# A change to a kernel

A Trainium2 kernel in raw Bass. Each change is traced through the code before it is run; then its result is given, and at the end why.

## The inputs

The reference program's inputs, by name, type and shape:

~~~text
x: float32 [3125, 64]
src: int32 [103125]
dst: int32 [103125]
edge_type_500: int32 [103125]
edge_type_8: int32 [103125]
edge_weight: float32 [103125]
L0_gnn_edge_W: float32 [3, 129, 64]
L0_gnn_edge_b: float32 [3, 64]
L0_gnn_node_W: float32 [3, 128, 64]
L0_gnn_node_b: float32 [3, 64]
L1_gnn_W_enc: float32 [64, 64]
L1_gnn_b_enc: float32 [64]
L1_gnn_W_rel: float32 [8, 64, 64]
L1_gnn_W_self: float32 [64, 64]
L1_gnn_bias: float32 [64]
L2_gnn_W1l: float32 [64, 64]
L2_gnn_b1: float32 [64]
L2_gnn_W1r: float32 [64, 64]
L2_gnn_W2l: float32 [64, 64]
L2_gnn_b2: float32 [64]
L2_gnn_W2r: float32 [64, 64]
L3_gnn_relation_embed: float32 [500, 64]
L3_gnn_ln_gamma: float32 [2, 64]
L3_gnn_ln_beta: float32 [2, 64]
L3_gnn_W_h: float32 [2, 64, 128]
L3_gnn_W_t: float32 [2, 64, 128]
L3_gnn_W_r: float32 [2, 64, 128]
L3_gnn_att_h: float32 [2, 2, 64]
L3_gnn_att_t: float32 [2, 2, 64]
L3_gnn_att_r: float32 [2, 2, 64]
L3_gnn_W_o: float32 [2, 128, 64]
~~~

## The kernel

This version passes the check below. Parts that the changes do not touch are left out, as marked.

~~~python
import numpy as np
import concourse.bass as bass
from concourse import mybir
from contextlib import ExitStack
FP32, BF16, FP16 = mybir.dt.float32, mybir.dt.bfloat16, mybir.dt.float16
I32, I16, U32 = mybir.dt.int32, mybir.dt.int16, mybir.dt.uint32
ALU = mybir.AluOpType
ACT = mybir.ActivationFunctionType
AX = mybir.AxisListType
ds = bass.ds
P = 128
D = 64
NODES = 3125
EDGES = 103125
BLK = -(-NODES // P)
ROWS = -(-EDGES // P)
RTILES = -(-ROWS // P)
TAIL = EDGES - (ROWS - 1) * P
GRP = 13
STEPS = ROWS // GRP
QUARTERS = 375
CHUNKS = 4 * QUARTERS
assert CHUNKS >= (EDGES + BLK * BLK * (P - 1)) // P + 3 * BLK and GRP * STEPS == ROWS
KT = -(-CHUNKS // P)
NONE = 255
BIG = 3.0e38
# ... lines 27 to 35 stand in the diff
        self.h, self.at = handle, 0
def after(eng, sem, value, apart=False):
    if not isinstance(value, int):
        eng.wait_ge(sem.h, value)
        if apart or eng.engine == mybir.EngineType.Pool:
            eng.nop(nofuse=True)
    elif value > 0:
        eng.wait_ge(sem.h, value)
class Program:
    def __init__(self, nc, ctx, ins, out):
        self.nc, self.ctx, self.ins, self.out = nc, ctx, ins, out
        self.sems = {}
        self.names = {}
    def sb(self, name, shape, dt, ctx=None):
        self.names[name] = n = self.names.get(name, 0) + 1
        return (ctx or self.ctx).enter_context(self.nc.sbuf_tensor(f"{name}_{n}", shape, dt))
    def ps(self, name, shape, ctx, dt=FP32):
# ... lines 53 to 62 left out
def chain(eng, sem, ops):
    for op in ops:
        op().then_inc(sem.h, 1)
        sem.at += 1
        eng.wait_ge(sem.h, sem.at)
def constants(p):
# ... lines 69 to 74 left out
    p.upper = p.sb("upper", [P, P], FP32)
    p.ones = p.sb("ones", [P, P], FP32)
    p.onesb = p.sb("onesb", [P, 2], BF16)
    made, ready = p.sem("iotas"), p.sem("dve")
    with p.block() as block:
        @block.gpsimd
        def _(eng):
            eng.iota(p.row[:], [[1, P]], base=0, channel_multiplier=0,
                     allow_small_or_imprecise_dtypes=True).then_inc(made.h, 1)
            eng.iota(p.col[:], [[P, 8]], base=0, channel_multiplier=1,
                     allow_small_or_imprecise_dtypes=True).then_inc(made.h, 1)
            made.at += 2
        @block.vector
        def _(eng):
            eng.wait_ge(made.h, 2)
# ... lines 90 to 100 left out
def load_edges(p, s):
    nc, ins = p.nc, p.ins
    ctx = ExitStack()
    with ctx:
        raw = p.sb("raw", [P, 4, RTILES, P], I32, ctx)
        part = p.sb("part", [P, 6, RTILES, P], I32, ctx)
# ... lines 107 to 113 left out
        full = RTILES - 1
        last = ROWS - 1 - full * P
        with p.block() as block:
            @block.gpsimd
            def _(eng):
                eng.memset(raw[:, 0:2, full, :], 31 * P).then_inc(filled.h, 1)
                eng.memset(raw[:, 2:4, full, :], 0).then_inc(filled.h, 1)
                eng.memset(frow[:, 3, full, :], 0.0).then_inc(filled.h, 1)
                filled.at += 3
            @block.sync
            def _(eng):
                eng.wait_ge(filled.h, f0 + 3)
                for i, a in enumerate(srcs + [ins["edge_weight"]]):
# ... lines 127 to 131 left out
                    eng.dma_start(to[last:last + 1, full, 0:TAIL],
                                  a[(ROWS - 1) * P:EDGES].unsqueeze(0)).then_inc(loaded.h, 16)
# ... lines 134 to 175 left out
            def _(eng):
                for i in range(7):
                    for j in range(RTILES):
# ... lines 179 to 183 left out
                        eng.copy(to, turned[:, n % 2, 0:k]).then_inc(got.h, 1)
# ... lines 185 to 189 left out
def count_buckets(p, s):
    nc = p.nc
    ctx = ExitStack()
    with ctx:
# ... lines 194 to 198 left out
        with p.block() as block:
            @block.vector
            def _(eng):
                eng.memset(s.before[:, 0, :], 0.0)
                def step(g, h):
                    after(eng, pe, p0 + g - 1 if not (isinstance(g, int) and g < 2) else 0)
                    one_hot_columns(eng, so[:, h], s.edge_cols[:, 0, ds(g * GRP, GRP)], p).then_inc(v.h, 1)
                    one_hot_columns(eng, do_[:, h], s.edge_cols[:, 1, ds(g * GRP, GRP)], p).then_inc(v.h, 1)
# ... lines 207 to 213 left out
                for b in range(BLK):
                    h = s.before[:, 1:ROWS + 1, b]
                    eng.tensor_tensor_scan(h, s.ones_row[:], h, 0.0, ALU.mult, ALU.add).then_inc(v.h, 1)
# ... lines 217 to 219 left out
            def _(eng):
                def step(g, h):
                    after(eng, v, v0 + 2 * g + 2)
                    after(eng, act, a0 + g - 1 if not (isinstance(g, int) and g < 2) else 0)
                    for c in range(GRP):
                        mm = eng.matmul(counts[h][0:BLK, c * BLK:(c + 1) * BLK], so[:, h, c, :],
                                        do_[:, h, c, :], start=True, stop=True)
                    mm.then_inc(pe.h, 1)
# ... lines 228 to 246 left out
    ctx = ExitStack()
# ... lines 248 to 263 left out
        v, pe, ld, pool = p.sem("dve"), p.sem("pe"), p.sem("loaded"), p.sem("pool")
# ... lines 265 to 335 left out
def relation_scores(p, s):
    nc, ins = p.nc, p.ins
    ctx = ExitStack()
    W = HEADS * D
    with ctx:
# ... lines 341 to 348 left out
        v, pe, ld, act = p.sem("dve"), p.sem("pe"), p.sem("loaded"), p.sem("act")
        v0, p0, l0, a0 = v.at, pe.at, ld.at, act.at
        last = RELS_BIG - (RB - 1) * P
        with p.block() as block:
# ... lines 353 to 365 left out
            def _(eng):
                eng.wait_ge(ld.h, l0 + 64)
                for j in range(RB):
                    mm = eng.transpose(ps[:, j * P:(j + 1) * P], rel[:, j, :], p.ident[:])
                mm.then_inc(pe.h, 1)
                eng.wait_ge(v.h, v0 + 2)
                for j in range(RB):
                    for l in range(LAYERS):
                        mm = eng.matmul(po[:, j, l * W:(l + 1) * W], relT[0:D, j, :], wr[:, l, :],
                                        start=True, stop=True)
                mm.then_inc(pe.h, 1)
# ... lines 377 to 405 left out
def sort_edges(p, s):
    nc = p.nc
    ctx = ExitStack()
    GE = GRP * P
    with ctx:
# ... lines 411 to 432 left out
        hot, lookd, ready = p.sem("sort_hot"), p.sem("sort_found"), p.sem("sort_ready")
# ... lines 434 to 436 left out
        L, S = p.sem("dve_sort"), STEPS
        with p.block() as block:
# ... lines 439 to 460 left out
            def _(eng):
# ... lines 462 to 469 left out
                def step(g, h, first):
# ... lines 471 to 480 left out
                    one_hot_columns(eng, dox[:, h], s.edge_cols[:, 1, ds(g * GRP, GRP)], p).then_inc(hot.h, 1)
# ... lines 482 to 500 left out
                    eng.tensor_reduce(recs[:, h, :, 4:8],
                                      relg[h][:, 0:GRP * 12].rearrange("p (c i r) -> p c r i", i=3, r=4),
                                      AX.X, ALU.add).then_inc(ready.h, 1)
                body(eng, step)
            @block.tensor
            def _(eng):
                def step(g, h, first):
# ... lines 508 to 510 left out
                    for c in range(GRP):
# ... lines 512 to 514 left out
                        for t in range(RB):
                            mm = eng.matmul(relg[h][:, c * 12:(c + 1) * 12], tyT[:, h, t, c * P:(c + 1) * P],
                                            s.rel_parts[:, t].rearrange("p i r -> p (i r)"),
                                            start=(t == 0), stop=(t == RB - 1))
                    mm.then_inc(lookd.h, 1)
# ... lines 520 to 529 left out
                body(eng, step)
                for h in range(2):
                    eng.wait_ge(sent[h].h, 16 * GRP * S // 2)
def load_sorted(p, s):
    nc = p.nc
    ctx = ExitStack()
    with ctx:
        mixed = p.sb("mixed", [P, CHUNKS], FP32, ctx)
        rows = p.sb("rows", [P, 3, KT, P], FP16, ctx)
        parts = p.sb("ew_parts", [P, 3, CHUNKS], FP32, ctx)
# ... lines 540 to 545 stand in the diff
        with p.block() as block:
            @block.sync
            def _(eng):
                eng.dma_start(s.e[:].rearrange("p k r -> p (k r)"),
                              s.sorted_d[0:P * CHUNKS, :].rearrange("(p k) r -> p (k r)", p=P)
                              ).then_inc(ld.h, 16)
                for i in range(2):
                    eng.dma_start(blocks[:, i], s.blocks_d[i, 0:CHUNKS].partition_broadcast(P)).then_inc(ld.h, 16)
                eng.wait_ge(act.h, a0 + 3 * KT)
                full = KT - 1
                for i in range(3):
                    to = s.pos_rows[i]
                    eng.dma_start(to[0:full * P * P].rearrange("(j p e) -> p j e", p=P, e=P),
                                  rows[:, i, 0:full, :]).then_inc(ld.h, 16)
                    n = CHUNKS - full * P
                    eng.dma_start(to[full * P * P:CHUNKS * P].rearrange("(p e) -> p e", e=P),
                                  rows[0:n, i, full, :]).then_inc(ld.h, 16)
                eng.wait_ge(act.h, a0 + 6 * KT)
# ... lines 564 to 572 stand in the diff
            def _(eng):
                eng.wait_ge(ld.h, l0 + 48)
                chain(eng, v, [lambda: eng.scalar_tensor_tensor(
                    mixed[:], s.e[:, :, 2], float(P), s.e[:, :, 0], ALU.mult, ALU.add)])
                chain(eng, v, [
                    lambda: eng.tensor_copy(near[:], s.e[:, :, 3]),
                    lambda: eng.tensor_copy(parts[:, 0], near[:]),
                    lambda: eng.tensor_tensor(parts[:, 2], s.e[:, :, 3], near[:], ALU.subtract),
                    lambda: eng.tensor_copy(near[:], parts[:, 2]),
                    lambda: eng.tensor_copy(parts[:, 1], near[:]),
# ... lines 583 to 597 stand in the diff
                for i in range(6):
                    for j in range(KT):
                        n = i * KT + j
                        k = min(P, CHUNKS - j * P)
                        of = (parts[:, i - 3, j * P:j * P + k] if i > 2 else mixed[:, j * P:j * P + k] if i == 2
                              else s.e[:, j * P:j * P + k, i])
                        after(eng, act, a0 + n - 1 if n >= 2 else 0)
                        eng.transpose(ps[0:k, n % 2, 0:P], of, p.ident[:]).then_inc(pe.h, 1)
                        pe.at += 1
            @block.scalar
            def _(eng):
                for i in range(6):
                    for j in range(KT):
                        n = i * KT + j
                        k = min(P, CHUNKS - j * P)
# ... lines 613 to 616 left out
GB = 5
def linear(p, s, of, K, layers, setup=None):
    nc = p.nc
    ctx = ExitStack()
    with ctx:
# ... lines 622 to 627 left out
        G, NL = BLK // GB, len(layers)
        NO = len(op)
        with p.block() as block:
            @block.gpsimd
            def _(eng):
                def step(g):
                    if not isinstance(g, int):
                        after(eng, pe, g + p0)
                    eng.tensor_copy(held[:], of[:, ds(g * GB, GB), :]).then_inc(pool.h, 1)
# ... lines 637 to 641 left out
            def _(eng):
                with eng.Fori(0, G) as g:
                    after(eng, pool, g + (q0 + 1))
                    for b in range(GB):
                        mm = eng.transpose(tp[:, b * P:(b + 1) * P], held[:, b, :], p.ident[:])
                    mm.then_inc(pe.h, 1)
                    after(eng, v, g + (v0 + 1))
                    for n, (w, bias, N, func, out) in enumerate(layers):
                        if n >= NO:
                            after(eng, act, g * NL + (a0 + n - NO + 1))
                        for b in range(GB):
                            mm = eng.matmul(op[n % NO][:, b * N:(b + 1) * N], turned[0:K, b * P:(b + 1) * P],
                                            w, start=True, stop=bias is None)
                            if bias is not None:
                                mm = eng.matmul(op[n % NO][:, b * N:(b + 1) * N], p.ones[0:1, :], bias,
                                                start=False, stop=True)
                        mm.then_inc(mm_done.h, 1)
# ... lines 659 to 676 left out
def fetch(p, pairs):
    ld = p.sem("loaded")
    with p.block() as block:
        @block.sync
        def _(eng):
            for to, of in pairs:
                eng.dma_start(to, of).then_inc(ld.h, 16)
                ld.at += 16
            eng.wait_ge(ld.h, ld.at)
def on_vector(p, ops):
    v = p.sem("dve")
    with p.block() as block:
        @block.vector
        def _(eng):
            chain(eng, v, [lambda op=op: op(eng) for op in ops])
def split_stage(p, x, parts):
    on_vector(p, [
        lambda e: e.tensor_copy(parts[0], x),
        lambda e: e.tensor_tensor(x, x, parts[0], ALU.subtract),
        lambda e: e.tensor_copy(parts[1], x),
        lambda e: e.tensor_tensor(parts[2], x, parts[1], ALU.subtract)])
def layernorm(p, x, out, tmp, gamma=None, beta=None):
    ctx = ExitStack()
# ... lines 700 to 737 left out
def load_words(p, eng, table, t, count):
    of = p.ctl[32 * table:32 * table + 1, ds(t * CTL, count * CTL)]
    _, words = p.nc.values_load_multi_w_load_instructions(
        of, [eng.engine], min_val=0, max_val=WORD,
        skip_runtime_bounds_check_because="the table is computed here from block numbers that are clamped to 0..24")
    return words
def dst_at(words, q, most):
    return (words[0] % LOW if q == 0 else words[q]).with_bounds(min_val=0, max_val=most)
def src_at(words, most):
    return (words[0] >> 16).with_bounds(min_val=0, max_val=most)
def edge_pass(p, s, rows, cols, field, hot_dt, table, banks, hot_parts, gather, scatter, G_shape,
              vector=None, scalar=None, finish=None, pool=None, free_when_made=False, H=2, turn_dt=BF16, extra=None):
    nc = p.nc
    ctx = ExitStack()
    NR, NH = len(rows), len(hot_parts)
    ND = NR + (1 if extra else 0)
    with ctx:
        idx = p.sb("idx", [P, 4, NR, 4 * P], FP16, ctx)
        hotT = p.sb("hotT", [P, 2, NH, 4 * P], turn_dt, ctx)
        hot = p.sb("hot", [P, 2, 4, P], hot_dt, ctx)
# ... lines 758 to 760 left out
        if banks:
            acc = p.ps("acc", [P, banks * 512], ctx)
        G = G_shape(ctx)
        idx_in = [p.sem(f"positions_{c}") for c in range(4)]
        turned, hots = p.sem("gather_hot"), p.sem("scatter_hot")
        gathered, taken, made, scattered = (p.sem(x) for x in ("gathered", "taken", "made", "scattered"))
# ... lines 767 to 776 left out
        def scatter_positions(eng, t, c, field):
            eng.tensor_copy(place[:, c % 2].unsqueeze(2), s.e[:, ds(t * 4, 4), field:field + 1]).then_inc(placed.h, 1)
            later(eng, placed, pl0, t + 1)
        env = dict(scatter_positions=scatter_positions, placed=placed, place=place, idx=idx, hotT=hotT, hot=hot, acc=acc if banks else None, G=G, later=later,
                   gathered=gathered, taken=taken, made=made, scattered=scattered, hots=hots,
                   g0=g0, t0=t0, m0=m0, sc0=sc0, h0=h0)
        with p.block() as block:
            @block.sync
            def _(eng):
                def step(t, c):
# ... lines 787 to 791 left out
                    if extra:
                        if not isinstance(t, int) or t >= 4:
                            later(eng, gathered, g0, t * H - 3 * H)
                        eng.dma_start(extra[0][0:EW, c], extra[1][:, ds(t * (4 * P), 4 * P)]).then_inc(idx_in[c].h, 16)
# ... lines 796 to 851 left out
            def _(eng):
                for b in range(banks):
                    eng.matmul(acc[:, b * 512:(b + 1) * 512], s.zeros[:, 0:P], s.zeros[:], start=True, stop=True,
                               skip_group_check=True)
                def step(t, c, held, gathers=True, scatters=True):
# ... lines 857 to 865 left out
                    for h in range(H):
                        if gathers:
                            later(eng, made if free_when_made else taken, m0 if free_when_made else t0,
                                  t * H + h - H + 1)
                            gather(eng, c, h, at, env).then_inc(gathered.h, 1)
                        if scatters:
                            later(eng, made, m0, t * H + h - H + 1)
                            scatter(eng, c, h, was, env).then_inc(scattered.h, 1)
# ... lines 874 to 877 left out
                with eng.Fori(1, Q // 4) as i:
                    held = None
                    for c in range(4):
                        held = step(i * 4 + c, c, held, scatters=scatter is not None)
                held = None
                for t in range(Q // 4 * 4, Q):
                    held = step(t, t % 4, held, scatters=scatter is not None)
                if scatter is not None:
                    step(Q, Q % 4, held, gathers=False)
                    scattered.at += pairs
                gathered.at += pairs
        placed.at += Q
        if not free_when_made:
            taken.at += pairs
        if scatter is not None:
            made.at += pairs
def gnn_layer(p, s, l, degrees):
# ... lines 895 to 921 stand in the diff
                j = (2 * c + h) % 4
                env["later"](eng, env["made"], env["m0"], t * 2 + h - 3)
                env["later"](eng, env["gathered"], env["g0"], t * 2 + h + 1)
                eng.tensor_reduce(sums[:, j], env["G"][h][:, 0:6 * D].rearrange("p (k q f) -> p k f q", q=3, f=D),
                                  AX.X, ALU.add).then_inc(env["taken"].h, 1)
        def scalar(eng, t, c, env):
            for h in range(2):
# ... lines 929 to 963 stand in the diff
            for h in range(2):
# ... lines 965 to 996 stand in the diff
            for h in range(2):
# ... lines 998 to 1006 stand in the diff
    ctx = ExitStack()
    with ctx:
        sums = p.sb("sums", [P, 2, 4, HEADS], FP32, ctx)
        offs = p.sb("offs", [P, 2, 4, P], FP32, ctx)
        same = p.sb("same", [P, 2, 4, P], FP32, ctx)
        steps, topped, offset, sames = (p.sem(x) for x in ("score_steps", "topped", "offset", "same"))
        sd0, to0, of0, sa0 = steps.at, topped.at, offset.at, sames.at
        def gather(eng, c, h, at, env):
            for k in range(2):
                q = 2 * h + k
                for side in range(2):
                    mm = eng.matmul(env["G"][h][:, k * 6:(k + 1) * 6], env["hotT"][:, c % 2, side, q * P:(q + 1) * P],
                                    s.small[side][:, ds(dst_at(at, q, 24 * SMALL) if side else src_at(at, 24 * SMALL), 6)], start=(side == 0), stop=(side == 1))
            return mm
        def pool(eng, t, c, env):
# ... lines 1022 to 1027 left out
            eng.tensor_scalar(offs[:, c % 2], same[:, c % 2], BIG, -BIG, ALU.mult, ALU.add).then_inc(offset.h, 1)
        def vector(eng, t, c, env):
            o = c % 2
            for h in range(2):
                env["later"](eng, env["gathered"], env["g0"], t * 2 + h + 1)
                eng.tensor_reduce(sums[:, o, 2 * h:2 * h + 2], env["G"][h][:, 0:12].rearrange(
                    "p (k i r) -> p k r i", i=3, r=HEADS), AX.X, ALU.add).then_inc(env["taken"].h, 1)
            env["later"](eng, env["taken"], env["t0"], t * 2 + 2)
            eng.tensor_tensor(sums[:, o], sums[:, o], s.e[:, ds(t * 4, 4), 4 + 2 * l:6 + 2 * l],
                              ALU.add).then_inc(steps.h, 1)
            env["later"](eng, steps, sd0, t * 2 + 1)
            eng.scalar_tensor_tensor(sums[:, o], sums[:, o], 0.01, sums[:, o], ALU.mult, ALU.max).then_inc(steps.h, 1)
            env["later"](eng, steps, sd0, t * 2 + 2)
            eng.tensor_copy(s.score[:, ds(t * 4, 4), :], sums[:, o])
            words = load_words(p, eng, 3, t, 1)
            env["later"](eng, offset, of0, t + 1)
            for q in range(4):
                at = src_at(words, 24 * SMALL) * (P // SMALL)
                for h in range(HEADS):
# ... lines 1047 to 1049 left out
                    eng.scalar_tensor_tensor(best, offs[:, o, q], sums[:, o, q, h:h + 1], best,
                                             ALU.add, ALU.max).then_inc(topped.h, 1)
        edge_pass(p, s, [s.pos_rows[0], s.pos_rows[1]], None, None, BF16, 3, 0,
                  [(0, 0), (1, 0)], gather, None, lambda c: [p.ps("G", [P, 512], c) for _ in range(2)],
# ... lines 1054 to 1058 left out
def reduce_tops(p, s):
    ctx = ExitStack()
    with ctx:
# ... lines 1062 to 1065 left out
        with p.block() as block:
            @block.gpsimd
            def _(eng):
                def step(b):
                    if not isinstance(b, int):
                        after(eng, pe, b + p0)
                    for h in range(HEADS):
                        eng.tensor_copy(held[:, h, :], s.top[h][:, ds(b * P, P)]).then_inc(pool.h, 1)
# ... lines 1074 to 1078 left out
            def _(eng):
                with eng.Fori(0, BLK) as b:
                    after(eng, pool, b * HEADS + (q0 + HEADS))
                    for h in range(HEADS):
                        mm = eng.transpose(ps[:, 0, h * P:(h + 1) * P], held[:, h, :], p.ident[:])
                    mm.then_inc(pe.h, 1)
# ... lines 1085 to 1094 left out
def exp_pass(p, s):
    ctx = ExitStack()
    with ctx:
        sums = p.sb("sums", [P, 4, 2, HEADS], FP32, ctx)
        less = p.sb("less", [P, 4, 2, HEADS], FP32, ctx)
        msgs = p.sb("msgs", [P, 4, 2, HEADS], FP32, ctx)
        lessed = p.sem("lessed")
        le0 = lessed.at
        def gather(eng, c, h, at, env):
            for k in range(2):
                q = 2 * h + k
                mm = eng.matmul(env["G"][h][:, k * 6:(k + 1) * 6], env["hotT"][:, c % 2, 0, q * P:(q + 1) * P],
                                s.small[0][:, ds(src_at(at, 24 * SMALL), 6)], start=True, stop=True)
            return mm
        def scatter(eng, c, h, at, env):
            j = (2 * (c - 1) + h) % 4
            for k in range(2):
                q = 2 * h + k
                mm = eng.matmul(env["acc"][:, ds(src_at(at, 24 * SMALL), HEADS)], env["hot"][:, (c - 1) % 2, q, :], msgs[:, j, k, :],
                                start=False, stop=False, skip_group_check=True)
            return mm
        def vector(eng, t, c, env):
            for h in range(2):
                j = (2 * c + h) % 4
                env["later"](eng, env["gathered"], env["g0"], t * 2 + h + 1)
                eng.tensor_reduce(sums[:, j], env["G"][h][:, 0:12].rearrange(
                    "p (k i r) -> p k r i", i=3, r=HEADS), AX.X, ALU.add).then_inc(env["taken"].h, 1)
# ... lines 1122 to 1125 left out
        def scalar(eng, t, c, env):
            for h in range(2):
# ... lines 1128 to 1131 left out
                eng.activation(msgs[:, j], less[:, j], ACT.Exp).then_inc(env["made"].h, 1)
        def finish(eng, env):
            act = p.sem("act")
            eng.copy(s.z[:], env["acc"][:, 0:BLK * SMALL].rearrange("p (b i) -> p b i", i=SMALL)[:, :, 0:HEADS]).then_inc(act.h, 1)
            act.at += 1
        edge_pass(p, s, [s.pos_rows[0]], None, 0, FP32, 3, 1, [(0, 0)],
                  gather, scatter, lambda c: [p.ps("G", [P, 512], c) for _ in range(2)], vector, scalar,
                  {"scalar": finish})
        lessed.at += 2 * QUARTERS
def spread_pass(p, s, out):
    ctx = ExitStack()
    table = out.rearrange("p b f -> p (b f)")
    W = HEADS * D
    Q = QUARTERS
    with ctx:
        idx = p.sb("idx", [P, 4, 4 * P], FP16, ctx)
        hotT = p.sb("hotT", [P, 2, 4 * P], FP32, ctx)
        hot = p.sb("hot", [P, 2, 4, P], FP32, ctx)
        place = p.sb("place", [P, 2, 4], FP32, ctx)
        share = p.sb("share", [P, 2, 4 * HEADS], FP32, ctx)
        msgs = p.sb("msgs", [P, 2, 4, W], FP32, ctx)
        acc = p.sb("acc", [P, BLK * W], FP32, ctx)
        G = [[p.ps("G", [P, 512], ctx) for _ in range(2)] for _ in range(2)]
        S = [p.ps("S", [P, 512], ctx) for _ in range(2)]
# ... lines 1156 to 1158 left out
        made = [p.sem("made_a"), p.sem("made_b")]
# ... lines 1160 to 1168 left out
        with p.block() as block:
# ... lines 1170 to 1180 left out
            def _(eng):
                def step(t, c):
                    reach(eng, hots, h0, t - 1)
                    eng.tensor_copy(place[:, c % 2].unsqueeze(2), s.e[:, ds(t * 4, 4), 0:1]).then_inc(placed.h, 1)
# ... lines 1185 to 1192 left out
            def _(eng):
                def gather_hot(t, c):
# ... lines 1195 to 1199 left out
                    eng.tensor_scalar(hotT[:, c % 2], idx[:, c], p.col[:, 0:1], None, ALU.is_equal).then_inc(turned.h, 1)
                def fold(t, c):
# ... lines 1202 to 1205 left out
                    eng.tensor_tensor(to, S[c % 2][:, 0:W], to, ALU.add).then_inc(folded.h, 1)
                def step(t, c):
# ... lines 1208 to 1218 left out
                    eng.tensor_tensor(msgs[:, c % 2, 0:2].rearrange("p q (r f) -> p (q r) f", f=D),
                                      G[c % 2][0][:, 0:2 * W].rearrange("p (k f) -> p k f", f=D),
                                      share[:, c % 2, 0:2 * HEADS].unsqueeze(2).to_broadcast([P, 2 * HEADS, D]),
                                      ALU.mult).then_inc(made[0].h, 1)
                eng.memset(acc[:], 0.0).then_inc(folded.h, 1)
# ... lines 1224 to 1240 left out
            def _(eng):
                def step(t, c):
# ... lines 1243 to 1249 left out
                    op.then_inc(made[1].h, 1)
# ... lines 1251 to 1253 left out
            def _(eng):
                def gather(t, c, at):
                    reach(eng, turned, tu0, t + 1)
                    for b in range(2):
                        reach(eng, made[b], m0[b], t - 1)
                        for k in range(2):
                            q = 2 * b + k
                            mm = eng.matmul(G[c % 2][b][:, k * W:(k + 1) * W], hotT[:, c % 2, q * P:(q + 1) * P],
                                            table[:, ds(dst_at(at, q, 24 * W), W)], start=True, stop=True)
                        mm.then_inc(gathered[b].h, 1)
                def scatter(t, c):
                    reach(eng, hots, h0, t + 1)
                    reach(eng, folded, f0, t)
                    for q in range(4):
                        if q % 2 == 0:
                            reach(eng, made[q // 2], m0[q // 2], t + 1)
                        mm = eng.matmul(S[c % 2][:, 0:W], hot[:, c % 2, q, :], msgs[:, c % 2, q, :],
                                        start=(q == 0), stop=(q == 3))
                    mm.then_inc(scattered.h, 1)
                def step(t, c):
                    gather(t, c, load_words(p, eng, 2, t, 1))
                    if not isinstance(t, int) or t > 0:
                        scatter(t - 1, c - 1)
                quarters(eng, step)
                scatter(Q - 1, Q - 1)
                scattered.at += Q
                for b in range(2):
                    gathered[b].at += Q
def message_net(p, s):
# ... lines 1283 to 1289 stand in the diff
        bsd = p.sb("bsd", [1, 3, 2, D], FP32, ctx)
# ... lines 1291 to 1314 stand in the diff
        layernorm(p, s.cat[:, :, 0:D], s.x[:], s.cat[:, :, D:2 * D])
def relation_net(p, s):
    ins = p.ins
    ctx = ExitStack()
    with ctx:
        s.wide = [p.sb(f"wide{r}", [P, BLK * 3 * D], BF16, ctx) for r in range(RELS)]
        own = p.sb("own", [P, BLK, D], FP32, ctx)
        first = ExitStack()
        with first:
            u = p.sb("u_r", [P, BLK, P], FP32, first)
            wenc = p.sb("wenc", [D, D], FP32, first)
            wself = p.sb("wself", [D, D], FP32, first)
            wrel = p.sb("wrel", [D, RELS // 2, 2, D], FP32, first)
            bs = p.sb("bs_r", [1, 2, D], FP32, first)
# ... lines 1329 to 1333 left out
            linear(p, s, s.cat, D, [(wself[:], bs[:, 1], D, ACT.Copy, own)])
            for i in range(RELS // 2):
                linear(p, s, s.cat, D, [(wrel[:, i].rearrange("d b f -> d (b f)"), None, 2 * D, ACT.Copy, u)])
                for k in range(2):
                    w = s.wide[2 * i + k][:].rearrange("p (b q f) -> p b q f", q=3, f=D)
                    split_stage(p, u[:, :, k * D:(k + 1) * D], [w[:, :, q, :] for q in range(3)])
        relation_pass(p, s)
        a, b = s.cat[:, :, 0:D], s.cat[:, :, D:2 * D]
        on_vector(p, [lambda e: e.tensor_tensor(b, b, own[:], ALU.add),
                      lambda e: e.tensor_scalar(b, b, 0.0, None, ALU.max),
                      lambda e: e.tensor_tensor(a, a, b, ALU.add),
                      lambda e: e.tensor_tensor(a, a, s.x[:], ALU.add)])
        layernorm(p, a, s.x[:], b)
def sage_net(p, s):
# ... lines 1348 to 1354 stand in the diff
        on_vector(p, [lambda e: e.tensor_copy(a, s.x[:]),
                      lambda e: e.tensor_scalar(s.deg[:], s.deg[:], 1.0, None, ALU.max),
                      lambda e: e.reciprocal(s.deg[:], s.deg[:])])
        fetch(p, [(w[0:D, 0], ins["L2_gnn_W1r"]), (w[D:P, 0], ins["L2_gnn_W1l"]),
# ... lines 1359 to 1366 stand in the diff
        layernorm(p, a, s.x[:], b)
def attention_net(p, s):
    ins = p.ins
    ctx = ExitStack()
    W = HEADS * D
    with ctx:
        s.score = p.sb("score", [P, CHUNKS, HEADS], FP32, ctx)
        ent = p.sb("ent", [P, BLK, D], FP32, ctx)
        s.ah = p.sb("ah", [P, BLK, D], FP32, ctx)
        s.most = p.sb("most", [P, BLK, HEADS], FP32, ctx)
# ... lines 1377 to 1379 left out
        s.small = [p.sb(f"small{i}", [P, BLK * SMALL], BF16, ctx) for i in range(2)]
# ... lines 1381 to 1395 left out
        for l in range(LAYERS):
# ... lines 1397 to 1399 left out
            first = ExitStack()
# ... lines 1401 to 1430 left out
def load_nodes(p, s):
    v, ld = p.sem("dve"), p.sem("loaded")
    v0 = v.at
    full, rest = BLK - 1, NODES - (BLK - 1) * P
    with p.block() as block:
# ... lines 1436 to 1440 left out
        def _(eng):
            eng.wait_ge(v.h, v0 + 3)
            x = p.ins["x"]
            eng.dma_start(s.x[:, 0:full, :], x[0:full * P, :].rearrange("(b q) f -> q b f", q=P)).then_inc(ld.h, 16)
            eng.dma_start(s.x[0:rest, full, :], x[full * P:NODES, :]).then_inc(ld.h, 16)
            ld.at += 32
            eng.wait_ge(ld.h, ld.at)
def store_nodes(p, s, out):
    ld = p.sem("loaded")
    full, rest = BLK - 1, NODES - (BLK - 1) * P
    with p.block() as block:
        @block.sync
        def _(eng):
            eng.dma_start(out[0:full * P, :].rearrange("(b q) f -> q b f", q=P), s.x[:, 0:full, :]).then_inc(ld.h, 16)
            eng.dma_start(out[full * P:NODES, :], s.x[0:rest, full, :]).then_inc(ld.h, 16)
# ... lines 1456 to 1459 left out
def build(nc, ins, out, debug=None):
    ctx = ExitStack()
    with ctx:
# ... lines 1463 to 1471 left out
        first = ExitStack()
        with first:
# ... lines 1474 to 1476 left out
            s.before = p.sb("before", [BLK, ROWS + 1, BLK], FP32, first)
# ... lines 1478 to 1481 left out
            with p.block() as block:
                @block.gpsimd
                def _(eng):
# ... lines 1485 to 1487 left out
                    eng.memset(s.empty[:, :, 0:2], float(NONE)).then_inc(pool.h, 1)
# ... lines 1489 to 1493 left out
        s.pos_rows = [p.dram(f"pos_rows{i}", [CHUNKS * P], FP16) for i in range(3)]
        s.ew_rows = p.dram("ew_rows_d", [EW, CHUNKS * P], BF16)
        s.e = p.sb("e", [P, CHUNKS, REC], FP32)
        p.ctl = p.sb("ctl", [P, (QUARTERS + 1) * CTL], I32)
        s.x = p.sb("x_now", [P, BLK, D], FP32)
        s.cat = p.sb("cat", [P, BLK, P], FP32)
        s.deg = p.sb("deg", [P, BLK], FP32)
# ... lines 1501 to 1528 left out
~~~

## The check

Each version is built for the chip and then run in the instruction-level simulator with its race detector on. The run must end, and the outputs must be finite and agree with the reference within bounds. A version can fail by a data race, a semaphore race, a deadlock, NaN or inf, wrong values, a read of memory that it has not written, or a refusal by the build. The simulator fills memory that was never written with NaN and refuses most reads of bytes that still belong to an earlier tile.

## Change 1, to the kernel above

~~~diff
--- before.py
+++ after.py
@@ -27,9 +27,11 @@
 REC = 8
 CTL = 4
 LOW, WORD = 0x8000, 0x7fffffff
-EW = 9
+EW = 3
 RELS, RELS_BIG, HEADS, LAYERS = 8, 500, 2, 2
 SMALL = 8
+WIDE, FIVE = 102, 5
+LAST = 4 * 512 + 4 * WIDE
 RB = -(-RELS_BIG // P)
 class Counted:
     def __init__(self, handle):
@@ -540,6 +542,9 @@
         near = p.sb("ew_near", [P, CHUNKS], BF16, ctx)
         ew_rows = p.sb("ew_rows", [P, 3, KT, P], BF16, ctx)
         blocks = p.sb("blocks", [P, 3, CHUNKS], FP32, ctx)
+        fives = p.sb("fives", [P, CHUNKS], FP32, ctx)
+        upper = p.sb("upper_f", [P, QUARTERS, 1], FP32, ctx)
+        upper_i = p.sb("upper_i", [P, QUARTERS, 1], I32, ctx)
         ps = p.ps("rowp", [P, 2, 512], ctx)
         ld, v, pe, act = (p.sem(x) for x in ("loaded", "dve", "pe", "act"))
         l0, v0, p0, a0 = ld.at, v.at, pe.at, act.at
@@ -564,9 +569,9 @@
                 for i in range(EW):
                     to = s.ew_rows[i]
                     eng.dma_start(to[0:full * P * P].rearrange("(j p e) -> p j e", p=P, e=P),
-                                  ew_rows[:, i // 3, 0:full, :]).then_inc(ld.h, 16)
+                                  ew_rows[:, i, 0:full, :]).then_inc(ld.h, 16)
                     eng.dma_start(to[full * P * P:CHUNKS * P].rearrange("(p e) -> p e", e=P),
-                                  ew_rows[0:n, i // 3, full, :]).then_inc(ld.h, 16)
+                                  ew_rows[0:n, i, full, :]).then_inc(ld.h, 16)
                 ld.at += 48 + 96 + 32 * EW
                 eng.wait_ge(ld.h, ld.at)
             @block.vector
@@ -583,15 +588,30 @@
                     lambda: eng.tensor_tensor(parts[:, 2], parts[:, 2], near[:], ALU.subtract),
                     lambda: eng.memset(p.ctl[:], 0)])
                 src, dst = 0, 1
-                for table, plus, times in ((0, D, 3 * D), (1, D, D), (2, 2 * D, 2 * D), (3, SMALL, SMALL)):
+                chain(eng, v, [lambda: eng.tensor_scalar(fives[:], blocks[:, dst, :], float(FIVE), 512.0 - FIVE * WIDE,
+                                                         ALU.is_ge, ALU.mult)])
+                for k in range(2, BLK // FIVE):
+                    chain(eng, v, [
+                        lambda: eng.tensor_scalar(blocks[:, 2, :], blocks[:, dst, :], float(k * FIVE),
+                                                  512.0 - FIVE * WIDE, ALU.is_ge, ALU.mult),
+                        lambda: eng.tensor_tensor(fives[:], fives[:], blocks[:, 2, :], ALU.add)])
+                for table, plus, times in ((0, WIDE, 3 * D), (1, WIDE, P), (2, 2 * D, 2 * D), (3, SMALL, SMALL)):
                     q = 32 * table
                     at = blocks[q:q + 1, 2, :]
-                    first = at.rearrange("o (t c) -> o t c", c=4)[:, :, 0:1]
                     of = blocks[q:q + 1, src, :].rearrange("o (t c) -> o t c", c=4)[:, :, 0:1]
+                    if plus == WIDE:
+                        chain(eng, v, [lambda: eng.scalar_tensor_tensor(
+                            at, blocks[q:q + 1, dst, :], float(plus), fives[q:q + 1], ALU.mult, ALU.add)])
+                    else:
+                        chain(eng, v, [lambda: eng.tensor_scalar(at, blocks[q:q + 1, dst, :], float(plus), None, ALU.mult)])
+                    words = p.ctl[q:q + 1, 0:QUARTERS * CTL]
+                    first = words.rearrange("o (t c) -> o t c", c=4)[:, :, 0:1]
                     chain(eng, v, [
-                        lambda: eng.tensor_scalar(at, blocks[q:q + 1, dst, :], float(plus), None, ALU.mult),
-                        lambda: eng.scalar_tensor_tensor(first, of, 65536.0 * times, first, ALU.mult, ALU.add),
-                        lambda: eng.tensor_copy(p.ctl[q:q + 1, 0:QUARTERS * CTL], at)])
+                        lambda: eng.tensor_copy(words, at),
+                        lambda: eng.tensor_scalar(upper[q:q + 1], of, float(times), None, ALU.mult),
+                        lambda: eng.tensor_copy(upper_i[q:q + 1], upper[q:q + 1]),
+                        lambda: eng.tensor_scalar(upper_i[q:q + 1], upper_i[q:q + 1], 16, None, ALU.logical_shift_left),
+                        lambda: eng.tensor_tensor(first, first, upper_i[q:q + 1], ALU.bitwise_or)])
             @block.tensor
             def _(eng):
                 eng.wait_ge(v.h, v0 + 7)
@@ -895,27 +915,25 @@
     ctx = ExitStack()
     with ctx:
         sums = p.sb("sums", [P, 4, 2, D], FP32, ctx)
-        msgs = p.sb("msgs", [P, 4, 2, D], FP32, ctx)
+        msgs = p.sb("msgs", [P, 4, 2, WIDE], FP32, ctx)
+        on_vector(p, [lambda e: e.memset(msgs[:], 0.0), lambda e: e.memset(msgs[:, :, :, D:D + 1], 1.0)])
         def gather(eng, c, h, at, env):
             for k in range(2):
                 q = 2 * h + k
                 for side in range(2):
                     mm = eng.matmul(env["G"][h][:, k * 3 * D:(k + 1) * 3 * D],
                                     env["hotT"][:, c % 2, side, q * P:(q + 1) * P],
-                                    s.table3[side][:, ds(dst_at(at, q, 24 * D) * 3 if side else src_at(at, 24 * 3 * D), 3 * D)],
+                                    s.table3[side][:, ds(dst_at(at, q, LAST) * 2 if side else src_at(at, 24 * 3 * D), 3 * D)],
                                     start=(side == 0), stop=False)
-                mm = eng.matmul(env["G"][h][:, k * 3 * D:k * 3 * D + D], s.ew_now[:, c, q * P:(q + 1) * P],
-                                s.we9[:, l, :], start=False, stop=True)
+                mm = eng.matmul(env["G"][h][:, k * 3 * D:(k + 1) * 3 * D], s.ew_now[:, c, q * P:(q + 1) * P],
+                                s.we3[:, l].rearrange("p q f -> p (q f)"), start=False, stop=True)
             return mm
         def scatter(eng, c, h, at, env):
             j = (2 * (c - 1) + h) % 4
             for k in range(2):
                 q = 2 * h + k
-                mm = eng.matmul(env["acc"][:, ds(dst_at(at, q, 24 * D), D)], env["hot"][:, (c - 1) % 2, q, :], msgs[:, j, k, :],
+                mm = eng.matmul(env["acc"][:, ds(dst_at(at, q, LAST), WIDE)], env["hot"][:, (c - 1) % 2, q, :], msgs[:, j, k, :],
                                 start=False, stop=False, skip_group_check=True)
-                if degrees:
-                    mm = eng.matmul(env["acc"][:, 4 * 512:5 * 512][:, ds(dst_at(at, q, 24 * D) >> 6, 1)], env["hot"][:, (c - 1) % 2, q, :],
-                                    p.ones[:, 0:1], start=False, stop=False, skip_group_check=True)
             return mm
         def vector(eng, t, c, env):
             for h in range(2):
@@ -929,35 +947,37 @@
                 j = (2 * c + h) % 4
                 env["later"](eng, env["taken"], env["t0"], t * 2 + h + 1)
                 env["later"](eng, env["scattered"], env["sc0"], t * 2 + h - 3)
-                eng.activation(msgs[:, j], sums[:, j], ACT.Relu).then_inc(env["made"].h, 1)
+                eng.activation(msgs[:, j, :, 0:D], sums[:, j], ACT.Relu).then_inc(env["made"].h, 1)
         def finish(eng, env):
             act = p.sem("act")
-            eng.copy(s.cat[:, :, D:2 * D], env["acc"][:, 0:BLK * D].rearrange("p (b f) -> p b f", f=D)).then_inc(act.h, 1)
+            eng.copy(cat_five(s), by_five(env["acc"])[:, :, :, 0:D]).then_inc(act.h, 1)
             act.at += 1
             if degrees:
-                eng.copy(s.deg[:], env["acc"][:, 2048:2048 + BLK]).then_inc(act.h, 1)
+                eng.copy(s.deg[:].rearrange("p (g j) -> p g j", j=FIVE).unsqueeze(3), by_five(env["acc"])[:, :, :, D:D + 1]
+                         ).then_inc(act.h, 1)
                 act.at += 1
-        edge_pass(p, s, [s.pos_rows[0], s.pos_rows[1]], None, 1, FP32, 0, 5 if degrees else 4, [(0, 0), (1, 0)], gather, scatter,
+        edge_pass(p, s, [s.pos_rows[0], s.pos_rows[1]], None, 1, FP32, 0, FIVE, [(0, 0), (1, 0)], gather, scatter,
                   lambda c: [p.ps("G", [P, 512], c) for _ in range(2)], vector, scalar, {"scalar": finish}, extra=(s.ew_now, s.ew_rows))
 def relation_pass(p, s):
     ctx = ExitStack()
     with ctx:
-        msgs = p.sb("msgs", [P, 4, 2, 3 * D], BF16, ctx)
+        msgs = p.sb("msgs", [P, 4, 2, 3, WIDE], BF16, ctx)
+        on_vector(p, [lambda e: e.memset(msgs[:], 0.0)])
         def gather(eng, c, h, at, env):
             for k in range(2):
                 q = 2 * h + k
                 for r in range(RELS):
                     mm = eng.matmul(env["G"][h][:, k * 3 * D:(k + 1) * 3 * D],
                                     env["hotT"][:, c % 2, r, q * P:(q + 1) * P],
-                                    s.wide[r][:, ds(src_at(at, 24 * D) * 3, 3 * D)], start=(r == 0), stop=(r == RELS - 1))
+                                    s.wide[r][:, ds(src_at(at, 24 * 3 * D), 3 * D)], start=(r == 0), stop=(r == RELS - 1))
             return mm
         def scatter(eng, c, h, at, env):
             j = (2 * (c - 1) + h) % 4
             for k in range(2):
                 q = 2 * h + k
                 for part in range(3):
-                    mm = eng.matmul(env["acc"][:, ds(dst_at(at, q, 24 * D), D)], env["hot"][:, (c - 1) % 2, q, :],
-                                    msgs[:, j, k, part * D:(part + 1) * D], start=False, stop=False,
+                    mm = eng.matmul(env["acc"][:, ds(dst_at(at, q, LAST), WIDE)], env["hot"][:, (c - 1) % 2, q, :],
+                                    msgs[:, j, k, part], start=False, stop=False,
                                     skip_group_check=True)
             return mm
         def scalar(eng, t, c, env):
@@ -965,32 +985,38 @@
                 j = (2 * c + h) % 4
                 env["later"](eng, env["gathered"], env["g0"], t * 2 + h + 1)
                 env["later"](eng, env["scattered"], env["sc0"], t * 2 + h - 3)
-                op = eng.copy(msgs[:, j], env["G"][h][:, 0:6 * D].rearrange("p (k f) -> p k f", f=3 * D))
+                op = eng.copy(msgs[:, j, :, :, 0:D], env["G"][h][:, 0:6 * D].rearrange("p (k q f) -> p k q f", q=3, f=D))
                 op.then_inc(env["made"].h, 1)
-        edge_pass(p, s, [s.pos_rows[2]], None, 1, BF16, 1, 4, [(0, r) for r in range(RELS)], gather, scatter,
+        edge_pass(p, s, [s.pos_rows[2]], None, 1, BF16, 0, FIVE, [(0, r) for r in range(RELS)], gather, scatter,
                   lambda c: [p.ps("G", [P, 512], c) for _ in range(2)], None, scalar, {"scalar": sums_out(p, s)},
                   free_when_made=True)
+def by_five(acc):
+    return acc[:, 0:FIVE * 512].rearrange("p (g r) -> p g r", r=512)[:, :, 0:FIVE * WIDE].rearrange(
+        "p g (j k) -> p g j k", k=WIDE)
+def cat_five(s):
+    return s.cat[:, :, D:2 * D].rearrange("p (g j) f -> p g j f", j=FIVE)
 def sums_out(p, s):
     def finish(eng, env):
         act = p.sem("act")
-        eng.copy(s.cat[:, :, D:2 * D], env["acc"][:, 0:BLK * D].rearrange("p (b f) -> p b f", f=D)).then_inc(act.h, 1)
+        eng.copy(cat_five(s), by_five(env["acc"])[:, :, :, 0:D]).then_inc(act.h, 1)
         act.at += 1
     return finish
 def neighbour_pass(p, s, table):
     ctx = ExitStack()
     with ctx:
-        msgs = p.sb("msgs", [P, 4, 2, D], FP32, ctx)
+        msgs = p.sb("msgs", [P, 4, 2, WIDE], FP32, ctx)
+        on_vector(p, [lambda e: e.memset(msgs[:], 0.0)])
         def gather(eng, c, h, at, env):
             for k in range(2):
                 q = 2 * h + k
-                mm = eng.matmul(env["G"][h][:, k * D:(k + 1) * D], env["hotT"][:, c % 2, 0, q * P:(q + 1) * P],
-                                table[:, ds(src_at(at, 24 * D), D)], start=True, stop=True)
+                mm = eng.matmul(env["G"][h][:, k * P:(k + 1) * P], env["hotT"][:, c % 2, 0, q * P:(q + 1) * P],
+                                table[:, ds(src_at(at, 24 * P), P)], start=True, stop=True)
             return mm
         def scatter(eng, c, h, at, env):
             j = (2 * (c - 1) + h) % 4
             for k in range(2):
                 q = 2 * h + k
-                mm = eng.matmul(env["acc"][:, ds(dst_at(at, q, 24 * D), D)], env["hot"][:, (c - 1) % 2, q, :],
+                mm = eng.matmul(env["acc"][:, ds(dst_at(at, q, LAST), WIDE)], env["hot"][:, (c - 1) % 2, q, :],
                                 msgs[:, j, k, :], start=False, stop=False, skip_group_check=True)
             return mm
         def scalar(eng, t, c, env):
@@ -998,9 +1024,9 @@
                 j = (2 * c + h) % 4
                 env["later"](eng, env["gathered"], env["g0"], t * 2 + h + 1)
                 env["later"](eng, env["scattered"], env["sc0"], t * 2 + h - 3)
-                eng.copy(msgs[:, j], env["G"][h][:, 0:2 * D].rearrange("p (k f) -> p k f", f=D)
+                eng.copy(msgs[:, j, :, 0:D], env["G"][h][:, 0:2 * P].rearrange("p (k f) -> p k f", f=P)[:, :, 0:D]
                          ).then_inc(env["made"].h, 1)
-        edge_pass(p, s, [s.pos_rows[0]], None, 1, FP32, 1, 4, [(0, 0)], gather, scatter,
+        edge_pass(p, s, [s.pos_rows[0]], None, 1, FP32, 1, FIVE, [(0, 0)], gather, scatter,
                   lambda c: [p.ps("G", [P, 512], c) for _ in range(2)], None, scalar, {"scalar": sums_out(p, s)},
                   free_when_made=True, turn_dt=FP32)
 def score_pass(p, s, l):
@@ -1283,7 +1309,7 @@
     ins = p.ins
     ctx = ExitStack()
     with ctx:
-        s.table3 = [p.sb(f"table_m{i}", [P, BLK * 3 * D], BF16, ctx) for i in range(2)]
+        s.table3 = [p.sb("table_m0", [P, BLK * 3 * D], BF16, ctx), p.sb("table_m1", [P, 2 * FIVE * 512], BF16, ctx)]
         u = p.sb("u_m", [P, BLK, P], FP32, ctx)
         wsd = p.sb("wsd", [D, 3, 2, D], FP32, ctx)
         wn = p.sb("wn", [P, 3, D], FP32, ctx)
@@ -1291,24 +1317,27 @@
         bn = p.sb("bn", [1, 3, D], FP32, ctx)
         we = p.sb("we", [1, 3, D], FP32, ctx)
         we_parts = p.sb("we_parts", [1, 3, 3, D], BF16, ctx)
-        s.we9 = p.sb("we9", [P, 3, D], BF16, ctx)
+        s.we3 = p.sb("we3", [P, 3, 3, D], BF16, ctx)
         s.ew_now = p.sb("ew_now", [P, 4, 4 * P], BF16, ctx)
         ew = ins["L0_gnn_edge_W"]
-        on_vector(p, [lambda e: e.memset(bsd[:], 0.0), lambda e: e.memset(s.we9[:], 0.0),
+        on_vector(p, [lambda e: e.memset(bsd[:], 0.0), lambda e: e.memset(s.we3[:], 0.0),
                       lambda e: e.memset(s.ew_now[:], 0.0), lambda e: e.tensor_copy(s.cat[:, :, 0:D], s.x[:])])
         fetch(p, [(wsd[:, l], ew[l, 0:2 * D, :].rearrange("(s d) f -> d s f", d=D)) for l in range(3)]
               + [(wn[:], ins["L0_gnn_node_W"].rearrange("l k f -> k l f")),
                  (bsd[:, :, 0, :], ins["L0_gnn_edge_b"].unsqueeze(0)),
                  (bn[:], ins["L0_gnn_node_b"].unsqueeze(0))]
               + [(we[:, l], ew[l, 2 * D:2 * D + 1, :]) for l in range(3)])
-        split_stage(p, we[:], [we_parts[:, i] for i in range(3)])
-        fetch(p, [(s.we9[3 * i + j:3 * i + j + 1], we_parts[:, j]) for i in range(3) for j in range(3)])
+        split_stage(p, we[:], [we_parts[:, :, i] for i in range(3)])
+        fetch(p, [(s.we3[i:i + 1], we_parts[:]) for i in range(3)])
         for l in range(3):
             linear(p, s, s.cat, D, [(wsd[:, l].rearrange("d s f -> d (s f)"),
                                      bsd[:, l].rearrange("o s f -> o (s f)"), 2 * D, ACT.Copy, u)])
-            for side in range(2):
-                parts = s.table3[side][:].rearrange("p (b q f) -> p b q f", q=3, f=D)
-                split_stage(p, u[:, :, side * D:(side + 1) * D], [parts[:, :, q, :] for q in range(3)])
+            parts = s.table3[0][:].rearrange("p (b q f) -> p b q f", q=3, f=D)
+            split_stage(p, u[:, :, 0:D], [parts[:, :, q, :] for q in range(3)])
+            parts = s.table3[1][:].rearrange("p (g r) -> p g r", r=1024)[:, :, 0:FIVE * 2 * WIDE].rearrange(
+                "p g (j k) -> p g j k", k=2 * WIDE)
+            split_stage(p, u[:, :, D:2 * D].rearrange("p (g j) f -> p g j f", j=FIVE),
+                        [parts[:, :, :, q * D:(q + 1) * D] for q in range(3)])
             gnn_layer(p, s, l, l == 0)
             linear(p, s, s.cat, P, [(wn[:, l], bn[:, l], D, ACT.Relu, s.cat[:, :, 0:D])])
         on_vector(p, [lambda e: e.tensor_tensor(s.cat[:, :, 0:D], s.cat[:, :, 0:D], s.x[:], ALU.add)])
@@ -1348,7 +1377,6 @@
     ins = p.ins
     ctx = ExitStack()
     with ctx:
-        u = p.sb("u_s", [P, BLK, D], FP32, ctx)
         w = p.sb("w_s", [P, 2, D], FP32, ctx)
         bs = p.sb("bs_s", [1, 2, D], FP32, ctx)
         a, b = s.cat[:, :, 0:D], s.cat[:, :, D:2 * D]
@@ -1359,8 +1387,7 @@
                   (w[0:D, 1], ins["L2_gnn_W2r"]), (w[D:P, 1], ins["L2_gnn_W2l"]),
                   (bs[:, 0], ins["L2_gnn_b1"].unsqueeze(0)), (bs[:, 1], ins["L2_gnn_b2"].unsqueeze(0))])
         for i in range(2):
-            on_vector(p, [lambda e: e.tensor_copy(u[:], a)])
-            neighbour_pass(p, s, u[:].rearrange("p b f -> p (b f)"))
+            neighbour_pass(p, s, s.cat[:].rearrange("p b f -> p (b f)"))
             on_vector(p, [lambda e: e.tensor_tensor(b, b, s.deg[:].unsqueeze(2).to_broadcast([P, BLK, D]), ALU.mult)])
             linear(p, s, s.cat, P, [(w[:, i], bs[:, i], D, ACT.Relu, a)])
         on_vector(p, [lambda e: e.tensor_tensor(a, a, s.x[:], ALU.add)])
~~~

### Trace

1. Hunks in order.
 - Constants: `EW` 9→3, new `WIDE` = 102, `FIVE` = 5, `LAST` = 2048 + 408 = 2456.
 - `load_sorted`: new SBUF `fives`, `upper`, `upper_i`. The ew stores index `i`. The `p.ctl` words of four tables are built by copy, shift and OR.
 - `gnn_layer`: `msgs` is 102 wide with a ones column at D, `we3` replaces `we9`, scatter goes into five banks, and the degree matmul is gone.
 - `relation_pass` moves to table 0 with padded `msgs`. New helpers `by_five` and `cat_five`.
 - `neighbour_pass`: the gather table is `s.cat`, 128 columns per block.
 - `message_net`: `table_m1` has 5120 columns; `we3`.
 - `sage_net`: `u` and its copy are removed.

2. Destination words. `fives` starts as `(b >= 5) * 2.0`, since 512 − 5·102 = 2; k = 2, 3, 4 each add 2 at 10, 15, 20. For tables 0 and 1, `at` = 102b + 2·floor(b/5). b = 0 gives 0, b = 4 gives 408 (columns 408..509), b = 5 gives 512, b = 12 gives 1228 = 2·512 + 2·102, and b = 24 gives 2456 = `LAST`. Every start plus 102 stays in one 512-column bank, because the last slot ends at column 510. The one-bank rule for a matmul output holds.

3. Can the packed word lose bits? Source times 192 reaches 4608, and 4608·65536 + 2456 is about 2^28.2. An fp32 sum would round 2456, because it is no longer a multiple of 64. The new code avoids that sum: for tables 0 and 1 `tensor_copy(words, at)` converts at most 2456 to int32. `upper` holds at most 4608 and is converted alone, then shifted by 16 as int32 and ORed in. The Trainium skill's page on DVE scalar operands and raw-bit mode says shifts and OR are exact on the 32-bit lane. The top value 301,989,888 + 2456 is below `WORD`. Decoding: `% LOW` keeps 15 bits and 2456 < 32768; `>> 16` restores 4608. Exact.

4. Order and legality of those ops. Each op stands in `chain`, which increments and then waits, so `upper_i` is read after its in-place shift and `first` after `words`. The lambdas capture `k`, `at` and `first`, but run inside the call before the loop moves on. Shapes: `words` is [1,1500], `first` is [1,375,1], `upper[q:q+1]` and `of` are [1,375,1]. The two-input ops take `blocks[q:q+1]` with `fives[q:q+1]`, and `first` with `upper_i[q:q+1]`. Both inputs start at partition q, so no quadrant mismatch arises. `blocks[:, 2, :]` is written before each read. How the builder encodes the immediate 16 does not show in the lines; all tensor operands are I32.

5. Counts in `load_sorted`. The tensor engine's `v0 + 7` is one scalar_tensor_tensor plus six ops ending at the second `parts[:, 2]` subtract; the additions come later. `ld`: 48 + 96 + 32·3, and the loops issue 3 + 6 + 6 DMAs, that is 48 + 96 + 96. Agrees. `ew_rows[:, i]` for i = 0..2 takes the three value parts where the old code repeated each three times. Growth is 6000 + 1500 + 1500 bytes beside about 63 KB of local tensors and roughly 75 KB of large persistent ones; the limit is far off.

6. Edge weight term. Is every product of parts still present? `split_stage` fills `we_parts[:, l, q]`, and each `s.we3[i:i+1]`, i = 0..2, receives the whole [1,3,3,64]. Row i of `ew_now` is value part i, so column block q collects (sum of value parts)·(weight part q). The vector reduction `"p (k q f) -> p k f q"` then adds q. All nine products appear. Rows 3..127 of `we3` and `ew_now` are memset to zero, so the 128-row contraction reads written bytes. The output now covers all 192 columns opened by `start=(side == 0)`. The start for k = 1 clears bits of the whole bank after k = 0's three matmuls have been issued, and nothing adds to k = 0 later; matmuls stay in program order on TensorE.

7. `table_m1`. Gather offset `dst_at(...) * 2` = 1024g + 204j. The writer splits `(g r)` with r = 1024, keeps 1020 columns, and splits j by 204, putting q at q·64. Slot 24: 4912 + 192 = 5104 ≤ 5120. Gathers read exactly the 192 written columns, never the pads. The split operands have three free dims; the skill's DVE page names three 3-D patterns for tensor_tensor, and its SBUF page keeps partitions in a separate channel count, so these fit.

8. Scatter and degrees. `msgs` is zeroed, then column 64 is set to 1.0, chained on Vector in a block of its own. ScalarE writes only `[:, j, :, 0:D]`, so the ones and zeros survive every reuse of slot j. The scatter adds 64 messages, one count and 37 zeros into the slot. Before the loop, `for b in range(banks)` with 5 writes all 512 columns of each bank with start, so bits are set and accumulation is defined. `env["scattered"]` at t·2 + h − 3 still guards slot reuse: pair n reuses the slot of pair n − 4, scattered when the count is n − 3. Closed.

9. PSUM space: 5 acc banks plus 2 G banks is 7 of 8, as layer 0 already had with degrees. The lines near 758 are left out, so any further bank there is unseen.

10. `finish`. `by_five(acc)[:, :, :, 0:D]` is [P,5,5,64] with steps 512, 102, 1, and `cat_five` has steps 640, 128, 1: equal shapes, inside 2560 columns. The degree copy is [P,5,5,1] on both sides. The waits before `finish` are left out, but it reads the same accumulator as before.

11. `relation_pass`. Table 0 carries src·192, which replaces `src·64·3`; the limit 4608 + 192 = 4800 equals the width of `wide`. The dst half of table 0 is the five-bank one. `msgs[:, j, k, part]` is 102 wide, pads memset. The copy from G is [P,2,3,64] on both sides.

12. `neighbour_pass` on `s.cat` directly. Could upper columns be unwritten, or overwritten under a reader? The preceding relation `finish` writes `s.cat[:, :, D:2 * D]`, and `layernorm(p, a, s.x[:], b)` uses it as scratch, so the bytes exist; those gathered columns land in G[64:128] of each k and `[:, :, 0:D]` drops them. During the pass the only printed writer of `s.cat` is `finish`. The scattered count follows gathers in TensorE order, with completion in program order, so a drained accumulator implies that the table reads are done. Table 1 uses `P` as its multiplier: 24·128 + 128 = 3200, the width of `s.cat`. G uses 256 columns. `hotT` and the table are both FP32.

13. Leftover users. Score, exp and spread passes use tables 3 and 2, whose words keep plain multiples (8 and 128) and are decoded as before. No printed line still names `we9` or the sage `u`.

14. Weighing: no fault was found. The riskiest new access is the PSUM slot at a runtime offset with 102 columns, closed by `LAST` and the `fives` sum keeping each slot inside a bank. Second is the gather from live `s.cat`, closed by the scatter count following the gathers. What remains is the unseen encoding of the integer shift and the hidden edge_pass lines. The forecast is that the version passes.

Verdict before the run: it passes the check (chance of passing: 84 in 100).

### Result

The version passed the check. It also gave the right result on a Trainium2 chip.

## Why change 1 passed

A near version read memory that it had not written, or went out of bounds:

~~~text
RuntimeError: Attempt to read data for sbuf tensor table_m1_1 (id: 79) accessed memory that's potentially conflicting with
  - rows_1 (line 53, 
~~~

From that version to this one:

~~~diff
--- before.py
+++ after.py
@@ -544,4 +544,6 @@
         blocks = p.sb("blocks", [P, 3, CHUNKS], FP32, ctx)
         fives = p.sb("fives", [P, CHUNKS], FP32, ctx)
+        upper = p.sb("upper_f", [P, QUARTERS, 1], FP32, ctx)
+        upper_i = p.sb("upper_i", [P, QUARTERS, 1], I32, ctx)
         ps = p.ps("rowp", [P, 2, 512], ctx)
         ld, v, pe, act = (p.sem(x) for x in ("loaded", "dve", "pe", "act"))
@@ -597,5 +599,4 @@
                     q = 32 * table
                     at = blocks[q:q + 1, 2, :]
-                    first = at.rearrange("o (t c) -> o t c", c=4)[:, :, 0:1]
                     of = blocks[q:q + 1, src, :].rearrange("o (t c) -> o t c", c=4)[:, :, 0:1]
                     if plus == WIDE:
@@ -604,7 +605,12 @@
                     else:
                         chain(eng, v, [lambda: eng.tensor_scalar(at, blocks[q:q + 1, dst, :], float(plus), None, ALU.mult)])
+                    words = p.ctl[q:q + 1, 0:QUARTERS * CTL]
+                    first = words.rearrange("o (t c) -> o t c", c=4)[:, :, 0:1]
                     chain(eng, v, [
-                        lambda: eng.scalar_tensor_tensor(first, of, 65536.0 * times, first, ALU.mult, ALU.add),
-                        lambda: eng.tensor_copy(p.ctl[q:q + 1, 0:QUARTERS * CTL], at)])
+                        lambda: eng.tensor_copy(words, at),
+                        lambda: eng.tensor_scalar(upper[q:q + 1], of, float(times), None, ALU.mult),
+                        lambda: eng.tensor_copy(upper_i[q:q + 1], upper[q:q + 1]),
+                        lambda: eng.tensor_scalar(upper_i[q:q + 1], upper_i[q:q + 1], 16, None, ALU.logical_shift_left),
+                        lambda: eng.tensor_tensor(first, first, upper_i[q:q + 1], ALU.bitwise_or)])
             @block.tensor
             def _(eng):
~~~

The weak point is the control word, which packs a source offset and a destination offset. In table 0 a source block s contributes 192·65536·s. From s = 3 that is 37,748,736, above 2^25, where fp32 values lie 4 apart; at s = 24 they lie 32 apart. Old destinations were multiples of 64 and survived. New ones are 102b + 2·floor(b/5), so 102 or 2456 would be rounded.

The near version formed the sum in fp32 with `65536.0 * times`. This version keeps the halves apart: for tables 0 and 1 `tensor_copy(words, at)` converts at most 2456, `upper_i` receives at most 4608, and `ALU.logical_shift_left` and `ALU.bitwise_or` join them. The Trainium skill's page on DVE scalar operands supports this: the fp32 ALU does not give exact integer arithmetic past 2^24, while raw-bit shifts and ORs are exact.

The near version's message names a read of `table_m1_1` conflicting with `rows_1`. The likely read is the gather at `dst_at(at, q, LAST) * 2` for q = 0: each unit of rounding moves it two columns. The split stages write only 192 of each 204 columns, so a shifted read meets pad bytes never written there, where `rows` had lain. The message does not give the columns.

The trace in hindsight. The forecast was right. Step 3 decided it: it asked whether the packed word loses bits and closed on the separate conversion, shift and OR. Its "no longer a multiple of 64" names the old property; the spacing near 2^28.2 is 32, and 2456 is not a multiple of that either, so the conclusion stands. Step 7 supplied the other half: the gather must hit exactly the written 192 columns. The pass settles step 4's open doubt about the immediate 16 and step 9's about PSUM banks behind left-out lines; step 10 rested on left-out waits before `finish`. The chip's right result is reported separately from the simulator's pass.

To carry over. When a change alters the stride of one of two offsets packed by fp32 arithmetic into a word, compare the new offsets with the fp32 spacing at the largest word, and check whether a rounded offset would reach unwritten padding.
